# A change to a kernel

A Trainium2 kernel in raw Bass for eight cores. Each change is traced through the code before it is run; then its result is given, and at the end why.

## The inputs

From the reference program:

~~~python
kernel_name = 'mk_seq_preln_d2_jaxref_1024_0c33b2'
~~~

The reference program's inputs, by name, type and shape, before any split over the cores:

~~~text
L0_attn_x: float32 [8, 2048, 1024]
L0_attn_Wqkv: float32 [3072, 1024]
L0_attn_bqkv: float32 [3072]
L0_attn_Wo: float32 [1024, 1024]
L0_attn_bo: float32 [1024]
L0_ffn_W1: float32 [4096, 1024]
L0_ffn_b1: float32 [4096]
L0_ffn_W2: float32 [1024, 4096]
L0_ffn_b2: float32 [1024]
L1_attn_Wq: float32 [1024, 256]
L1_attn_Wk: float32 [1024, 256]
L1_attn_Wv: float32 [1024, 1024]
L1_attn_Wo: float32 [1024, 1024]
L1_ffn_w_gate: int32 [3072, 1024]
L1_ffn_w_up: int32 [3072, 1024]
L1_ffn_w_down: int32 [1024, 3072]
~~~

## The kernel

This version passes the check below. Parts that the changes do not touch are left out, as marked.

~~~python
import itertools
import math
from contextlib import ExitStack
import numpy as np
import concourse.bass as bass
import concourse.mybir as mybir
from concourse.bass_utils import run_bass_kernel_spmd
F32 = mybir.dt.float32
BF16 = mybir.dt.bfloat16
I32 = mybir.dt.int32
AF = mybir.ActivationFunctionType
AL = mybir.AluOpType
AX = mybir.AxisListType
D = 1024
NFC = 8
# ... lines 16 to 67 left out
def build_program(T=2048):
    NT = T // 512
# ... lines 70 to 74 left out
    NKT = T // 128
# ... lines 76 to 79 left out
    NB = 8 * NT
# ... lines 81 to 91 left out
        ("wg1", [6, 8, 128, 512], I32), ("wu1", [6, 8, 128, 512], I32),
        ("wd1", [8, 24, 128, 128], I32),
    ]:
        dram[nm] = nc.dram_tensor(nm, shp, dt, kind="ExternalInput").ap()
    dram["out"] = nc.dram_tensor("out", [128, NFC * T], F32, kind="ExternalOutput").ap()
    dram["w1b"] = nc.dram_tensor("w1b", [NFC, 128, FF], BF16, kind="Internal").ap()
    dram["w2b"] = nc.dram_tensor("w2b", [NK0, 128, D], BF16, kind="Internal").ap()
    dram["den"] = nc.dram_tensor("den", [NB, 1024], F32, kind="Internal").ap()
    dram["rden"] = nc.dram_tensor("rden", [NB, 1024], F32, kind="Internal").ap()
    def sem(name):
        return st.enter_context(nc.semaphore(name))
    def sbuf(name, shp, dt, stk=st):
        return stk.enter_context(nc.sbuf_tensor(name, shp, dt))
# ... lines 105 to 111 stand in the diff
    BQ = sbuf("BQ", [128, 8], F32)
    BQ8 = sbuf("BQ8", [128, 8], F32)
    BK = sbuf("BK", [128, 8], F32)
    BV = sbuf("BV", [128, 8], BF16)
    BO = sbuf("BO", [128, 8], F32)
    BO2 = sbuf("BO2", [128, 8], F32)
    B1 = sbuf("B1", [128, NK0], F32)
    B2 = sbuf("B2", [128, 8], F32)
    CB = sbuf("CB", [128, 3], F32)
    HMASK = sbuf("HMASK", [128, 8], F32)
    IOTA16 = sbuf("IOTA16", [128, 8], F32)
    NRED = sbuf("NRED", [128, 12], F32)
    MX2 = sbuf("MX2", [128, 2], F32)
    NEGC = [sbuf(f"NEGC{i}", [128, 1], F32) for i in range(2)]
    DT = [sbuf(f"DT{i}", [128, 8], F32) for i in range(2)]
# ... lines 127 to 136 stand in the diff
        return nc.alloc_sbuf_tensor_at(name, [128, cols], dt, offset=xo + off)
    R_Y, R_XL, R_P, R_TU, R_RB = 65536, 98816, 131584, 139776, 152064
    R_WSL, R_TMP, R_WTB, R_QS, R_WP, R_WV = 156160, 168448, 170496, 176640, 184832, 193024
    V0 = at("V0", NTT * 8 * 192, BF16, 0)
    QP = [at(f"QP{i}", T, BF16, 49152 + 4096 * i) for i in range(2)]
    KP = [at(f"KP{i}", T, BF16, 57344 + 4096 * i) for i in range(2)]
    Y = at("Y0", NFC * T, BF16, R_Y)
    XLN0 = at("XLN0", NFC * T, BF16, R_XL)
    P = [at(f"P{i}", 1024, BF16, R_P + 2048 * i) for i in range(4)]
    TU = [at(f"TU{i}", 1024, F32, R_TU + 4096 * i) for i in range(3)]
    RB = [at(f"RB{i}", 512, F32, R_RB + 2048 * i) for i in range(2)]
    WSL = [at(f"WSL{i}", 1024, F32, R_WSL + 4096 * i) for i in range(3)]
    TMP = at("TMP", 1024, BF16, R_TMP)
# ... lines 150 to 152 left out
    WQP = [at(f"WQP{i}", 1024, BF16, R_WP + 2048 * i) for i in range(2)]
    WKP = [at(f"WKP{i}", 1024, BF16, R_WP + 4096 + 2048 * i) for i in range(2)]
# ... lines 155 to 163 left out
    XL = [at(f"XL{i}", NFC * 512, BF16, R_XL + 8192 * i) for i in range(NT)]
    HID = at("HID", NK0 * 512, BF16, R_Y)
    W1S = [at(f"W1S{i}", NFC * 512, BF16, (R_QS, R_WP, R_WSL)[i]) for i in range(3)]
# ... lines 167 to 169 left out
    LU = [at(f"LU{i}", 512, F32, R_SM[i]) for i in range(2)]
    LM = [at(f"LM{i}", 512, BF16, R_SM[i] + 2048) for i in range(2)]
    LR = [at(f"LR{i}", 512, BF16, R_SM[i] + 3072) for i in range(2)]
    WQ1 = at("WQ1", 8 * 256, BF16, R_WV + 8192)
    WK1 = at("WK1", 8 * 256, BF16, R_WV + 12288)
    WV1 = [at(f"WV1{i}", NFC * 512, BF16, (R_TMP, R_QS)[i]) for i in range(2)]
    VW = NTT * 1040
    V1 = at("V1", VW, BF16, R_Y)
    K1 = at("K1", 2 * T, BF16, R_TU)
    Q1 = [at(f"Q1{i}", 4 * 512, BF16, R_TU + 8192 + 4096 * i) for i in range(NT)]
    Y1 = [at(f"Y1{i}", 8 * 512, BF16, R_WP + 8192 * i) for i in range(2)]
    WO1 = at("WO1", 8 * 1024, BF16, R_TMP)
    P1 = [at(f"PA{i}", 1024, BF16, R_WV + 8192 + 2048 * i) for i in range(4)]
# ... lines 183 to 188 stand in the diff
    WUS = [at(f"WUS{i}", NFC * 512, BF16, R_WP + 8192 * i) for i in range(2)]
    WDS = [at(f"WDS{i}", NK1 * 128, BF16, (R_TMP, R_QS)[i]) for i in range(2)]
    v5 = V0.rearrange("p (t r g d) -> p t r g d", t=NTT, r=8, g=3)
    def xs(c, tc):
        return X[:, c * T + tc * 512: c * T + tc * 512 + 512]
    def x0s(c, t0, n):
        return XLN0[:, c * T + t0: c * T + t0 + n]
    d_b = sem("d_b")
    d_bv = sem("d_bv")
    d_x = [sem(f"d_x{i}") for i in range(NT)]
    d_wqk = [sem("d_wqk0"), sem("d_wqk1")]
    d_wv = [sem("d_wv0"), sem("d_wv1")]
    c_one = sem("c_one")
# ... lines 202 to 217 left out
    def ev_q(e, dst, px, pr):
        return e.tensor_scalar(dst, px, 0.125, BQ8[:, pr:pr + 1], AL.mult, AL.add)
# ... lines 220 to 223 left out
    def bound(e):
        e.drain()
        e.reduce_max(NRED[:, 8:9], NRED[:, 0:4], axis=AX.X)
        e.reduce_max(NRED[:, 9:10], NRED[:, 4:8], axis=AX.X)
        e.drain()
        e.tensor_mul(MX2[0:1, 0:1], NRED[0:1, 8:9], NRED[0:1, 9:10])
        e.tensor_mul(MX2[64:65, 1:2], NRED[64:65, 8:9], NRED[64:65, 9:10])
        e.drain().then_inc(g_mx, 1)
# ... lines 232 to 238 left out
    with ExitStack() as ps:
# ... lines 240 to 243 left out
        def start_pool(e):
# ... lines 245 to 259 left out
            e.iota(IOTA[:, :], [[1, 128]], channel_multiplier=-1,
                   allow_small_or_imprecise_dtypes=True)
            e.iota(IOTA16[:, :], [[16, 8]], channel_multiplier=-1,
                   allow_small_or_imprecise_dtypes=True)
            e.drain()
            e.tensor_single_scalar(MASK[:, 0:128], IOTA[:, :], 0.0, AL.is_ge)
            e.memset(MASK[:, 128:512], 1.0)
# ... lines 267 to 273 left out
        def start_pe(e):
# ... lines 275 to 322 left out
            e.matmul(PKQ[:, 0:2], ONES_F[:, :], MX2[:, :], start=True, stop=True).then_inc(ag_mm, 1)
        def start_act(e):
# ... lines 325 to 331 left out
            for tc in range(NT):
# ... lines 333 to 340 left out
                e.drain()
# ... lines 342 to 347 left out
            e.drain()
            e.activation(NRED[:, 11:12], NRED[:, 10:11], AF.Exp, scale=0.5)
            e.drain()
            e.activation(NEGC[0][:, :], NRED[:, 11:12], AF.Copy, scale=-1.0)
            e.drain()
        def start_dve(e):
            e.memset(ONES_F[:, :], 1.0)
            e.memset(ONES_M[:, :], 1.0 / 1024.0)
            e.memset(BLK[:, :], 0.0)
            e.drain()
# ... lines 358 to 362 left out
            e.drain().then_inc(c_one, 1)
# ... lines 364 to 369 left out
            def keys(tc):
                if tc == 0:
                    e.wait_ge(d_b, 16 * 5)
                    e.tensor_scalar_mul(BQ8[:, :], BQ[:, :], 0.125)
                    e.drain()
# ... lines 375 to 379 left out
            for tc in range(NT):
# ... lines 381 to 387 left out
                e.tensor_sub(xl, xb, MB[b][:, :].unsqueeze(1).broadcast_to([128, NFC, 512]))
                e.drain()
                e.wait_ge(l_r, tc + 1)
                e.tensor_mul(xl, xl, RR[b][:, :].unsqueeze(1).broadcast_to([128, NFC, 512])
# ... lines 392 to 395 left out
            e.drain()
            e.tensor_mul(KS[:, :], KP[0][:, :], KP[0][:, :]).then_inc(n_sq, 1)
            e.tensor_mul(QS[:, :], QP[0][:, :], QP[0][:, :]).then_inc(n_sq, 1)
            for j in range(8):
                e.wait_ge(an_mm, j + 1)
                e.reduce_max(NRED[:, j:j + 1], PKQ[:, (j % 2) * 512:(j % 2) * 512 + 512],
                             axis=AX.X).then_inc(an_ev, 1)
            bound(e)
            e.wait_ge(ag_mm, 1)
            e.reduce_max(NRED[:, 10:11], PKQ[:, 0:2], axis=AX.X)
            e.drain().then_inc(g_mx, 1)
# ... lines 407 to 439 left out
    y_app = sem("y_app")
    d_w1 = [sem(f"d_w1_{i}") for i in range(3)]
    d_w2 = [sem(f"d_w2_{i}") for i in range(3)]
    f_mm = sem("f_mm")
    f_gel = sem("f_gel")
    d_mm = sem("d_mm")
    d_ev = sem("d_ev")
    d_qk1 = sem("d_qk1")
    d_wv1 = [sem("d_wv1_0"), sem("d_wv1_1")]
    j_mm = sem("j_mm")
    j_act = sem("j_act")
    j_dve = sem("j_dve")
# ... lines 452 to 457 stand in the diff
    d_rs1 = sem("d_rs1")
# ... lines 459 to 464 stand in the diff
    u_rc = sem("u_rc")
    u_nrm = sem("u_nrm")
    u_mm = sem("u_mm")
    u_add = sem("u_add")
    d_gu = [sem("d_gu0"), sem("d_gu1")]
    d_wd = [sem("d_wd0"), sem("d_wd1")]
    g_mm = sem("g_mm")
    up_mm = sem("up_mm")
    g_sil = sem("g_sil")
    g_h = sem("g_h")
    n_mm = sem("n_mm")
    n_add = sem("n_add")
    NSTEP = NB * NKT
    FILL = []
    nv = 0
    for b in range(NB):
        pr, qc = divmod(b, NT)
        row = []
        if pr < 7:
            row = [[("K", 0), ("K", 1), ("K", 2)], [("K", 3), ("Q", 0), ("Q", 1)],
                   [("NK", 0), ("Q", 2), ("NK", 1), ("Q", 3), ("NK", 2), ("NK", 3)],
                   [("NQ", 0), ("NQ", 1), ("NQ", 2), ("NQ", 3), ("GB", 0)]][qc]
        if b in (7, 23):
            row = [("T", b // 16)] + row
        if pr < 4:
            for place_v in ((), (), (5,), (1, 3, 6))[qc]:
# ... lines 491 to 495 left out
    FBASE = [sum(len(r) for r in FILL[:b]) for b in range(NB + 1)]
    PIECES = [(5, 5, 5, 5, 5, 5, 2, 7, 7, 7, 7, 7, 7, 7, 7, 8)[b % 16] for b in range(NB)]
    SLABS = []
    for b in range(NB):
        steps = sum(PIECES[b - b % 16:b])
        SLABS.append(64 * (b // 16) + min(steps, 32) + max(0, steps - 32) // 2)
    SIZE = {"K": 8, "Q": 8, "V": 8, "NK": 1, "NQ": 1, "GB": 4, "T": 1, "B": 64}
    def fills_of(pair):
        return FBASE[NT * pair]
    with ExitStack() as ps:
        S = psum("S", [128, 2048], F32, ps)
        G = [psum("G0", [128, 1024], F32, ps), psum("G1", [128, 1024], F32, ps)]
# ... lines 508 to 513 left out
        def norm_bufs(k):
            late = 1 if k in (8, 9) else 0
            own = 1 if k >= 8 else 0
            pool = G[late]
            return (XL[k % 4], LSQ[late], LU[own], LM[own], LR[own], pool[:, 0:512], pool[:, 512:1024])
        def x_done(e, k):
            e.wait_ge((o_ev, d_ev, u_add)[k // 4], 8 * (k % 4 + 1))
        def cast(e, k, h):
            xv = X.rearrange("p (c t) -> p c t", c=NFC)[:, 4 * h:4 * h + 4, (k % 4) * 512:(k % 4) * 512 + 512]
            xl = XL[k % 4].rearrange("p (c t) -> p c t", c=NFC)[:, 4 * h:4 * h + 4, :]
# ... lines 524 to 527 left out
        def norm_pe(e, k):
            xl, sq, u, m, r, pm, pe2 = norm_bufs(k)
            e.wait_ge(y_cast, 2 * (k + 1))
            if k == 0:
                e.wait_ge(po_ev, NB)
# ... lines 533 to 546 left out
        def norm_act(e, k):
# ... lines 548 to 562 left out
            e.drain()
            e.activation(r[:, :], u[:, :], AF.Exp, scale=-0.5).then_inc(y_r, 1)
            yield
        def norm_dve(e, k):
# ... lines 567 to 584 left out
            for h in range(2):
                e.tensor_sub(x3[:, 4 * h:4 * h + 4, :], x3[:, 4 * h:4 * h + 4, :],
                             m[:, :].unsqueeze(1).broadcast_to([128, 4, 512]))
                yield
            e.drain()
            e.wait_ge(y_r, k + 1)
            for h in range(2):
                e.tensor_mul(x3[:, 4 * h:4 * h + 4, :], x3[:, 4 * h:4 * h + 4, :],
                             r[:, :].unsqueeze(1).broadcast_to([128, 4, 512])).then_inc(y_app, 1)
                yield
        def attn_pe(e):
            def scores(i):
                b, kt = divmod(i, NKT)
                pr, qc = divmod(b, NT)
                if i >= 2:
                    e.wait_ge(s_exp, i - 1)
                if qc == 0 and kt == 0 and pr > 0:
                    e.wait_ge(f_ev, FBASE[b - 2] + 4)
                for aa in range(2):
                    m = e.matmul(S[:, (i % 2) * 1024 + aa * 512: (i % 2) * 1024 + aa * 512 + 512],
                                 KP[pr % 2][64 * aa:64 * aa + 64, kt * 128:(kt + 1) * 128],
                                 QP[pr % 2][64 * aa:64 * aa + 64, qc * 512:(qc + 1) * 512],
                                 start=True, stop=True)
                m.then_inc(s_s, 1)
            def values(i):
                b, kt = divmod(i, NKT)
                pr = b // NT
                e.wait_ge(s_exp, i + 1)
                if kt == 0:
# ... lines 614 to 617 left out
                for aa in range(2):
                    v0 = kt * 8 * 192 + pr * 192 + 64 * aa
                    m = e.matmul(G[b % 2][:, aa * 512:(aa + 1) * 512], V0[:, v0:v0 + 128],
                                 P[i % 4][:, aa * 512:(aa + 1) * 512],
                                 start=(kt == 0), stop=(kt == NKT - 1))
                m.then_inc(s_pv, 1)
            def fill(b):
                nx = b // NT + 1
                pool = G[(b + 1) % 2]
                if b > 0:
                    e.wait_ge(po_ev, b)
                for j, (kind, a) in enumerate(FILL[b]):
# ... lines 630 to 643 left out
                    elif kind == "V":
# ... lines 645 to 652 left out
                    elif kind in ("NK", "NQ"):
# ... lines 654 to 657 left out
                    elif kind == "GB":
# ... lines 659 to 661 left out
                        e.matmul(px[:, 0:2], ONES_F[:, :], MX2[:, :],
                                 start=True, stop=True).then_inc(af_mm, 1)
                    elif kind == "T":
                        e.wait_ge(t_tot, a + 1)
                        e.matmul(px[:, 0:1], ONES_F[:, :], RS1[:, :],
# ... lines 667 to 681 left out
            for b in range(NB):
                pieces = fill(b) if FILL[b] else iter(())
                total = sum(SIZE[k] for k, _ in FILL[b])
                done = 0
                for kt in range(NKT):
                    i = b * NKT + kt
# ... lines 688 to 690 left out
                    want = min(total, max(total * (kt - 2) // 12, kt - 2)) if kt < 14 else total
                    while done < want:
                        next(pieces)
# ... lines 694 to 696 left out
        def attn_act(e):
            for i in range(NSTEP):
                b, kt = divmod(i, NKT)
                pr, qc = divmod(b, NT)
# ... lines 701 to 703 left out
                e.activation(P[i % 4][:, :], S[:, (i % 2) * 1024:(i % 2) * 1024 + 1024], AF.Exp,
                             bias=NEGC[pr % 2][:, 0:1]).then_inc(s_exp, 1)
                if qc == NT - 1 and kt == NKT - 1 and pr < 7:
                    e.wait_ge(g_mx, 2 * (pr + 2))
                    e.activation(NRED[:, 10:11], NRED[:, 10:11], AF.Ln)
                    e.drain()
                    e.activation(NRED[:, 11:12], NRED[:, 10:11], AF.Exp, scale=0.5)
                    e.drain()
                    e.activation(NEGC[(pr + 1) % 2][:, :], NRED[:, 11:12], AF.Copy, scale=-1.0)
                    e.drain()
        def attn_dve(e):
            def ternary():
                for w in range(2):
                    for s in range(32):
                        n = w * 64 + s
                        e.wait_ge(d_sl[n % 3], 16 * (n // 3 + 1))
                        e.reduce_sum(RACC[:, s:s + 1], WSL[n % 3][:, :], axis=AX.X,
                                     apply_absolute_value=True).then_inc(t_sum, 1)
                        if s == 31:
                            e.drain()
                            e.reduce_sum(RS1[:, 0:1], RACC[:, 0:32], axis=AX.X)
                            e.drain().then_inc(t_tot, 1)
                        yield
                    for s in range(32):
# ... lines 728 to 732 left out
                        e.tensor_single_scalar(TMP[:, :], WSL[n % 3][:, :], THRV[:, 1:2], AL.is_lt)
                        yield
                        e.drain()
                        e.scalar_tensor_tensor(WTB[m % 3][:, :], WSL[n % 3][:, :], THRV[:, 0:1],
                                               TMP[:, :], AL.is_gt, AL.subtract)
                        e.drain().then_inc(t_cmp, 1)
                        yield
            tern = ternary()
            def take_out(b):
                e.wait_ge(s_pv, (b + 1) * NKT)
                e.tensor_copy(TU[b % 3][:, :], G[b % 2][:, :]).then_inc(po_ev, 1)
# ... lines 744 to 746 left out
            def normalize(b):
                pr, qc = divmod(b, NT)
                y0 = pr * T + qc * 512
# ... lines 750 to 753 left out
                e.drain()
            def take_fill(b, j):
                kind, a = FILL[b][j]
                nx = b // NT + 1
                pool = G[(b + 1) % 2]
                px = pool[:, (j % 2) * 512:(j % 2) * 512 + 512]
                e.wait_ge(af_mm, FBASE[b] + j + 1)
                if kind == "K":
                    ev_k(e, KP[nx % 2][:, a * 512:(a + 1) * 512], px, nx).then_inc(f_ev, 1)
                    if a == NT - 1:
                        e.drain()
                        e.tensor_mul(KS[:, :], KP[nx % 2][:, :], KP[nx % 2][:, :]).then_inc(n_sq, 1)
                elif kind == "Q":
                    ev_q(e, QP[nx % 2][:, a * 512:(a + 1) * 512], px, nx).then_inc(f_ev, 1)
                    if a == NT - 1:
                        e.drain()
                        e.tensor_mul(QS[:, :], QP[nx % 2][:, :], QP[nx % 2][:, :]).then_inc(n_sq, 1)
                elif kind == "V":
                    e.tensor_copy(ev_v(a, 1), px.rearrange("p (r g d) -> p r g d", r=4, g=2)
                                  ).then_inc(f_ev, 1)
                elif kind == "NK":
                    e.reduce_max(NRED[:, a:a + 1], px, axis=AX.X).then_inc(f_ev, 1)
                elif kind == "NQ":
                    e.reduce_max(NRED[:, 4 + a:5 + a], px, axis=AX.X).then_inc(f_ev, 1)
                    if a == 3:
                        bound(e)
                elif kind == "GB":
                    e.reduce_max(NRED[:, 10:11], px[:, 0:2], axis=AX.X).then_inc(f_ev, 1)
                    e.drain().then_inc(g_mx, 1)
                elif kind == "T":
                    e.tensor_scalar(THRV[:, 0:1], px[:, 0:1], 1.0 / (32 * 128.0 * 1024.0), 1e-8,
                                    AL.mult, AL.max).then_inc(f_ev, 1)
                    e.drain()
                    e.tensor_scalar_mul(THRV[:, 0:1], THRV[:, 0:1], 0.5)
                    e.drain()
                    e.tensor_scalar_mul(THRV[:, 1:2], THRV[:, 0:1], -1.0)
                    e.drain()
                else:
                    e.tensor_add(BO2[:, :], px[:, 0:8], BO[:, :]).then_inc(f_ev, 1)
                    e.drain()
            for b in range(NB):
# ... lines 795 to 803 left out
                for j in range(gaps):
# ... lines 805 to 807 left out
                    while done < PIECES[b] * (j + 1) // gaps:
                        next(tern, None)
# ... lines 810 to 814 left out
            def residual(tc, fc):
# ... lines 816 to 819 left out
                e.scalar_tensor_tensor(xs(fc, tc), S[:, (g % 4) * 512:(g % 4) * 512 + 512],
                                       BO2[:, fc:fc + 1], xs(fc, tc), AL.add, AL.add
                                       ).then_inc(o_ev, 1)
            take_out(NB - 1)
            normalize(NB - 3)
            reciprocals(NB - 2)
            for tc in range(NT):
                norm = norm_dve(e, tc - 1) if tc > 0 else iter(())
                for fc in range(NFC):
                    residual(tc, fc)
                    if (tc, fc) == (0, 3):
                        reciprocals(NB - 1)
                    elif (tc, fc) == (0, 5):
                        normalize(NB - 2)
                    elif (tc, fc) == (1, 2):
                        normalize(NB - 1)
                    if fc in (0, 1, 4, 5, 6, 7):
                        next(norm, None)
                for _ in norm:
                    pass
        def attn_pool(e):
            e.tensor_single_scalar(HMASK[:, :], IOTA16[:, :], 0.0, AL.is_le)
            e.tensor_single_scalar(IOTA16[:, :], IOTA16[:, :], -16.0, AL.is_gt)
            e.drain()
            e.tensor_mul(HMASK[:, :], HMASK[:, :], IOTA16[:, :]).then_inc(c_msk, 1)
            def load_slab(n):
                w, r = divmod(n, 64)
# ... lines 847 to 849 left out
            for n in range(128):
# ... lines 851 to 856 left out
                w, r = divmod(n, 64)
# ... lines 858 to 865 left out
            for tc in range(NT):
                if tc == 0:
                    e.wait_ge(s_pv, NSTEP)
                elif tc == 2:
                    e.wait_ge(s_nrm, NB)
                e.dma_start(X.rearrange("p (c t) -> p c t", c=NFC)[:, :, tc * 512:(tc + 1) * 512],
                            dram["x"].rearrange("p (c t) -> p c t", c=NFC)[
                                :, :, tc * 512:(tc + 1) * 512]).then_inc(d_xr[tc], 16)
        def attn_sp(e):
# ... lines 875 to 885 left out
            for b in range(NB):
# ... lines 887 to 894 left out
            back(NB - 1)
        def wo0_pe(e):
            for g in range(NFC * NT):
                tc, fc = divmod(g, NFC)
# ... lines 899 to 901 left out
                if fc == 0:
                    e.wait_ge(s_nrm, NB - NT + tc + 1)
                if g >= 4:
                    e.wait_ge(o_ev, g - 3)
                elif g == 0:
                    e.wait_ge(s_exp, NSTEP)
                for c in range(NFC):
                    m = e.matmul(S[:, (g % 4) * 512:(g % 4) * 512 + 512],
# ... lines 910 to 919 left out
        def ffn0_pe(e):
            for tc in range(NT):
                e.wait_ge(y_app, 2 * (tc + 1))
                for i in range(NK0):
# ... lines 924 to 934 left out
                    for c in range(NFC):
                        m = e.matmul(S[:, (g % 4) * 512:(g % 4) * 512 + 512],
                                     W1S[n % 3][:, c * 512 + (i % 4) * 128: c * 512 + (i % 4) * 128 + 128],
                                     XL[tc][:, c * 512:(c + 1) * 512],
# ... lines 939 to 941 left out
                for dcc in range(NFC):
                    n = NFC * tc + dcc
                    e.wait_ge(d_w2[n % 3], 16 * (n // 3 + 1))
                    if n >= 2:
                        e.wait_ge(d_ev, n - 1)
                    for k in range(NK0):
                        m = e.matmul(G[1][:, (n % 2) * 512:(n % 2) * 512 + 512],
# ... lines 949 to 952 left out
        def ffn0_act(e):
            for tc in range(NT):
                norm = norm_act(e, 3 + tc)
                for i in range(NK0):
                    g = NK0 * tc + i
                    e.wait_ge(f_mm, g + 1)
                    e.activation(HID[:, i * 512:(i + 1) * 512], S[:, (g % 4) * 512:(g % 4) * 512 + 512],
                                 AF.Gelu, bias=B1[:, i:i + 1]).then_inc(f_gel, 1)
                    if i in (2, 4, 12, 14):
                        next(norm)
        def ffn0_dve(e):
            for tc in range(NT):
                for _ in norm_dve(e, 3 + tc):
                    pass
                for dcc in range(NFC):
                    n = NFC * tc + dcc
                    e.wait_ge(d_mm, n + 1)
                    e.scalar_tensor_tensor(xs(dcc, tc), G[1][:, (n % 2) * 512:(n % 2) * 512 + 512],
                                           B2[:, dcc:dcc + 1], xs(dcc, tc), AL.add, AL.add
                                           ).then_inc(d_ev, 1)
        def ffn0_sp(e):
# ... lines 974 to 982 left out
            e.wait_ge(f_ev, FBASE[NB])
            for n in range(3):
                load_w1(n)
            e.wait_ge(s_nrm, NB)
# ... lines 987 to 1003 left out
        def qkv1_pe(e):
            e.wait_ge(d_qk1, 32)
            for g in range(12 * NT):
                tc, j = divmod(g, 12)
                px = S[:, (g % 4) * 512:(g % 4) * 512 + 512]
# ... lines 1009 to 1012 left out
                elif g >= 4:
                    e.wait_ge((j_act, j_dve)[g % 2], (g - 4) // 2 + 1)
                if g in (4, 5):
                    e.wait_ge(d_wv1[g - 4], 16)
                for c in range(NFC):
                    if j < 4:
                        W = (WK1, WQ1)[j % 2]
                        m = e.matmul(px, W[:, c * 256 + (j // 2) * 128: c * 256 + (j // 2) * 128 + 128],
                                     XL[tc][:, c * 512:(c + 1) * 512],
                                     start=(c == 0), stop=(c == NFC - 1))
                    else:
                        x0 = c * 512 + ((j - 4) // 2) * 128
                        m = e.matmul(px, XL[tc][:, x0:x0 + 128], WV1[j % 2][:, c * 512:(c + 1) * 512],
                                     start=(c == 0), stop=(c == NFC - 1))
                m.then_inc(j_mm, 1)
# ... lines 1028 to 1041 stand in the diff
            return bass.AP(V1[:, 0:64].tensor, v0, [[VW, 128], [130, 4], [66, 2], [1, 64]])
        def v1_psum(px):
            return px.rearrange("p (r g d) -> p r g d", r=4, g=2)
        def qkv1_act(e):
            norm = norm_act(e, 7)
            for g in range(0, 12 * NT, 2):
                tc, j = divmod(g, 12)
                px = S[:, (g % 4) * 512:(g % 4) * 512 + 512]
                e.wait_ge(j_mm, g + 1)
                if j < 4:
                    k0 = (j // 2) * T + tc * 512
                    e.activation(K1[:, k0:k0 + 512], px, AF.Copy).then_inc(j_act, 1)
                else:
                    e.activation(v1_tile(g), v1_psum(px), AF.Copy).then_inc(j_act, 1)
                if g in (2, 4, 14, 16):
# ... lines 1057 to 1072 stand in the diff
                e.wait_ge(j_mm, g + 1)
                if j < 4:
                    for s in range(2):
                        q0 = (2 * s + j // 2) * 512
                        i = e.tensor_scalar_mul(Q1[tc][:, q0:q0 + 512], px, QM[:, s:s + 1])
                    i.then_inc(j_dve, 1)
                else:
# ... lines 1080 to 1104 stand in the diff
        def pieces_by(b, k):
            n = FIRST[b + 1] - FIRST[b]
            total = 16 if b in SUMS else 8 * len(OGRP[b])
            return -(-total * max(0, k - 2) // max(1, n - 3))
        def v1_weights(tt, p, aa):
            v0 = tt * 1040 + p * 130 + 2 * aa
            return V1[:, v0:v0 + 128]
        def project(e, px, tc, fc):
            for c in range(NFC):
                m = e.matmul(px, WO1[:, c * 1024 + fc * 128: c * 1024 + fc * 128 + 128],
                             Y1[tc % 2][:, c * 512:(c + 1) * 512],
                             start=(c == 0), stop=(c == NFC - 1))
                if c < NFC - 1:
                    yield
            m.then_inc(u_mm, 1)
            yield
        def att1_pe(e):
            def scores(i):
                b, kt = STEP[i]
                qc, p = divmod(b, 8)
                t, s = p // 4, p % 2
# ... lines 1126 to 1132 stand in the diff
                                 K1[r:r + 32, t * T + kt * 128: t * T + kt * 128 + 128],
                                 Q1[qc][r:r + 32, q0 + off:q0 + 512], start=True, stop=True)
                m.then_inc(u_s, 1)
            def values(i):
                b, kt = STEP[i]
                qc, p = divmod(b, 8)
                off = max(0, kt - 4 * qc) * 128
# ... lines 1140 to 1146 stand in the diff
                        e.wait_ge(u_add, 8 * ((b - 1) // 8 - 1) + OGRP[b - 1][-1] + 1)
                    elif b - 1 in SUMS:
                        e.wait_ge(y_w, SUMS[b - 1] + 1)
                for aa in range(2):
                    m = e.matmul(G[b % 2][:, aa * 512 + off:(aa + 1) * 512], v1_weights(kt, p, aa),
                                 P1[i % 4][:, aa * 512 + off:(aa + 1) * 512],
                                 start=(kt == 0), stop=(kt == 4 * qc + 3))
# ... lines 1154 to 1159 stand in the diff
                for j, fc in enumerate(OGRP[b]):
                    if j == 0:
                        e.wait_ge(u_po, b)
                    if b == 11 and j == 0:
                        e.wait_ge(d_wo1, 16)
                    if fc == 0:
                        e.wait_ge(u_nrm, 8 * (b // 8))
                    yield from project(e, pool[:, j * 512:(j + 1) * 512], b // 8 - 1, fc)
            e.wait_ge(j_act, 6 * NT)
            e.wait_ge(j_dve, 6 * NT)
            e.wait_ge(y_w, 8)
            scores(0)
            scores(1)
            for b in range(NB):
                pieces = fill(b)
                done = 0
                for k in range(FIRST[b + 1] - FIRST[b]):
                    i = FIRST[b] + k
                    if i + 2 < len(STEP):
                        scores(i + 2)
                    if i > 0:
                        values(i - 1)
                    while done < pieces_by(b, k):
                        next(pieces)
                        done += 1
                for _ in pieces:
                    pass
            values(len(STEP) - 1)
        def att1_act(e):
# ... lines 1189 to 1194 stand in the diff
                e.activation(
                    P1[i % 4].rearrange("p (a f) -> p a f", a=2)[:, :, off:512],
                    S[:, (i % 2) * 1024:(i % 2) * 1024 + 1024].rearrange(
                        "p (a f) -> p a f", a=2)[:, :, off:512],
                    AF.Square, bias=CB[:, 1:2]).then_inc(u_sq, 1)
# ... lines 1200 to 1217 stand in the diff
        def normalize1(e, b):
            qc, p = divmod(b, 8)
            y = Y1[qc % 2]
            if p == 0 and qc >= 2:
                e.wait_ge(u_mm, 8 * (qc - 1))
            e.wait_ge(d_rb1[b % 2], 32 * (b // 2 + 1))
            e.tensor_mul(y[0:64, p * 512:(p + 1) * 512], TU1[b % 3][0:64, 0:512], RB1[b % 2][0:64, :])
            e.tensor_mul(y[64:128, p * 512:(p + 1) * 512], TU1[b % 3][64:128, 512:1024],
                         RB1[b % 2][64:128, :]).then_inc(u_nrm, 1)
            e.drain()
        def residual1(e, px, tc, fc):
            e.wait_ge(u_mm, 8 * tc + fc + 1)
            e.tensor_add(xs(fc, tc), px, xs(fc, tc)).then_inc(u_add, 1)
# ... lines 1231 to 1273 stand in the diff
            normalize1(e, NB - 3)
            reciprocals1(e, NB - 2)
        def att1_sp(e):
            def back(b):
                e.wait_ge(u_rc, b + 1)
                e.dma_start(dram["rden"][b].rearrange("(p f) -> p f", f=8), DT1[b % 2][:, :]
                            ).then_inc(d_rs1, 16)
                e.wait_ge(d_rs1, 16 * (b + 1))
                if b >= 2:
                    e.wait_ge(u_nrm, b - 1)
                e.dma_start(RB1[b % 2][0:64, :], dram["rden"][b, 0:512].partition_broadcast(64)
                            ).then_inc(d_rb1[b % 2], 16)
                e.dma_start(RB1[b % 2][64:128, :], dram["rden"][b, 512:1024].partition_broadcast(64)
                            ).then_inc(d_rb1[b % 2], 16)
            for b in range(NB):
                e.wait_ge(u_po, b + 1)
                e.dma_start(dram["den"][b:b + 1, 0:512], TU1[b % 3][64:65, 0:512]).then_inc(d_dn1, 16)
                e.dma_start(dram["den"][b:b + 1, 512:1024], TU1[b % 3][63:64, 512:1024]
                            ).then_inc(d_dn1, 16)
                e.wait_ge(d_dn1, 32 * (b + 1))
                e.dma_start(DT1[b % 2][:, :], dram["den"][b].rearrange("(p f) -> p f", f=8)
                            ).then_inc(d_dt1[b % 2], 16)
                if b >= 1:
                    back(b - 1)
            back(NB - 1)
# ... lines 1299 to 1305 stand in the diff
                    fidx, col = divmod(i, 2)
                    n = 6 * tch + fidx // 4
                    if i % 8 == 0:
                        e.wait_ge(d_gu[n % 2], 32 * (n // 2 + 1))
                    if i < 2:
                        e.wait_ge(y_app, 2 * (8 + 2 * tch + col + 1))
                    if g > 1:
                        e.wait_ge(g_h, g - 1)
                    f0 = (fidx % 4) * 128
                    for W, bank, done in ((WGS, g % 2, g_mm), (WUS, 2 + g % 2, up_mm)):
                        for c in range(NFC):
                            m = e.matmul(S[:, bank * 512:(bank + 1) * 512],
                                         W[n % 2][:, c * 512 + f0: c * 512 + f0 + 128],
                                         XL[2 * tch + col][:, c * 512:(c + 1) * 512],
                                         start=(c == 0), stop=(c == NFC - 1))
                        m.then_inc(done, 1)
                    if g == 4:
                        e.wait_ge(u_po, NB)
                        e.wait_ge(u_nrm, NB)
                        for fc in range(NFC):
                            if fc >= 2:
                                e.wait_ge(u_add, 24 + fc - 1)
                            for _ in project(e, G[1][:, (fc % 2) * 512:(fc % 2) * 512 + 512], NT - 1, fc):
                                pass
                    elif g in (10, 22):
# ... lines 1331 to 1333 left out
                for q in range(16):
# ... lines 1335 to 1339 left out
                    elif n >= 2:
                        e.wait_ge(n_add, n - 1)
                    for k in range(NK1):
                        m = e.matmul(G[1][:, (n % 2) * 512:(n % 2) * 512 + 512],
# ... lines 1344 to 1347 left out
        def ffn1_act(e):
            norms = {10: norm_act(e, 10), 11: norm_act(e, 11)}
            for g in range(2 * NGU):
# ... lines 1351 to 1353 left out
                e.activation(SGT[:, :], S[:, (g % 2) * 512:(g % 2) * 512 + 512], AF.Silu,
                             scale=Q127).then_inc(g_sil, 1)
                if g in (6, 7, 11, 13):
                    next(norms[10])
                elif g in (18, 19, 23, 25):
                    next(norms[11])
        def ffn1_dve(e):
            norms = {10: norm_dve(e, 10), 11: norm_dve(e, 11)}
            for tch in range(2):
                for i in range(NGU):
                    g = NGU * tch + i
                    fidx, col = divmod(i, 2)
                    e.wait_ge(g_sil, g + 1)
                    e.wait_ge(up_mm, g + 1)
                    e.tensor_mul(HH[fidx][:, col * 512:(col + 1) * 512], SGT[:, :],
                                 S[:, (2 + g % 2) * 512:(2 + g % 2) * 512 + 512]).then_inc(g_h, 1)
                    if g == 1:
                        reciprocals1(e, NB - 1)
                        normalize1(e, NB - 2)
                    elif g == 3:
                        normalize1(e, NB - 1)
                    elif g == 4:
                        for fc in range(NFC):
                            residual1(e, G[1][:, (fc % 2) * 512:(fc % 2) * 512 + 512], NT - 1, fc)
                    elif g in (7, 8, 11, 12, 13, 14, 15):
                        next(norms[10])
                    elif g in (19, 20, 23, 24, 25, 26, 27):
                        next(norms[11])
                for q in range(16):
                    n = 16 * tch + q
                    dcc, col = divmod(q, 2)
                    xv = xs(dcc, 2 * tch + col)
                    e.wait_ge(n_mm, n + 1)
                    e.scalar_tensor_tensor(xv, G[1][:, (n % 2) * 512:(n % 2) * 512 + 512], Q127 * Q127,
                                           xv, AL.mult, AL.add).then_inc(n_add, 1)
        def ffn1_sp(e):
            for n in range(32):
                tch, q = divmod(n, 16)
                dcc, col = divmod(q, 2)
                o0 = dcc * T + (2 * tch + col) * 512
                e.wait_ge(n_add, n + 1)
                e.dma_start(dram["out"][:, o0:o0 + 512], xs(dcc, 2 * tch + col)).then_inc(d_out, 16)
            e.wait_ge(d_out, 16 * 32)
        def later_pool(e):
# ... lines 1398 to 1403 stand in the diff
                if hf == 1:
                    e.wait_ge(f_mm, NK0 * NT)
                e.dma_start(WV1[hf].rearrange("p (c f) -> p c f", f=512),
                            dram["wv1"].rearrange("p (c f) -> p c f", f=1024)[
                                :, :, hf * 512:(hf + 1) * 512]).then_inc(d_wv1[hf], 16)
            e.wait_ge(j_pre, 1)
            e.dma_start(WO1[:, :], dram["wo1"]).then_inc(d_wo1, 16)
            def load_g(n):
                e.dma_start(WGS[n % 2].rearrange("p (c f) -> p c f", f=512),
                            dram["wg1"][n % 6].rearrange("c p f -> p c f")).then_inc(d_gu[n % 2], 16)
            def load_u(n):
                e.dma_start(WUS[n % 2].rearrange("p (c f) -> p c f", f=512),
# ... lines 1416 to 1419 left out
            e.wait_ge(u_pv, FIRST[24])
# ... lines 1421 to 1423 left out
            e.wait_ge(u_nrm, NB)
# ... lines 1425 to 1491 left out
~~~

## The check

Each version is built for the chip and then run in the instruction-level simulator with its race detector on. The run must end, and the outputs must be finite and agree with the reference within bounds. A version can fail by a data race, a semaphore race, a deadlock, NaN or inf, wrong values, a read of memory that it has not written, or a refusal by the build. The simulator fills memory that was never written with NaN and refuses most reads of bytes that still belong to an earlier tile.

## Change 1, to the kernel above

~~~diff
--- before.py
+++ after.py
@@ -105,7 +105,6 @@
     def psum(name, shp, dt, stk):
         return stk.enter_context(nc.psum_tensor(name, shp, dt))
     d_out = sem("d_out")
-    ONES_F = sbuf("ONES_F", [128, 128], F32)
     ONES_M = sbuf("ONES_M", [128, 128], BF16)
     BLK = sbuf("BLK", [128, 128], BF16)
     MASK = sbuf("MASK", [128, 512], BF16)
@@ -127,10 +126,8 @@
     RACC = sbuf("RACC", [128, 32], F32)
     RS1 = sbuf("RS1", [128, 1], F32)
     THRV = sbuf("THRV", [128, 2], F32)
-    QM = sbuf("QM", [128, 2], F32)
-    XS = sbuf("XS", [128, 24], F32)
-    XSB = sbuf("XSB", [128, 24], BF16)
-    PRE = [sbuf(f"PRE{i}", [128, 24], F32) for i in range(2)]
+    PRE = sbuf("PRE", [128, 256], F32)
+    ONES_F = PRE[:, 0:128]
     X = sbuf("X", [128, NFC * T], F32)
     xo = nc.sbuf_base - 4 * NFC * T
     def at(name, cols, dt, off):
@@ -183,6 +180,10 @@
     TU1 = [at(f"TV{i}", 1024, F32, (R_P, R_P + 4096, R_XL + 2 * 8192)[i]) for i in range(3)]
     RB1 = [at(f"RC{i}", 512, F32, R_WSL + 8192 + 2048 * i) for i in range(2)]
     DT1 = DT
+    XS = at("XS", 128, F32, R_WP)
+    XSB = at("XSB", 128, BF16, R_WP + 512)
+    XS3 = at("XS3", 32, F32, R_WP + 768)
+    QM = at("QM", 2, F32, R_WP + 896)
     HH = [at(f"HH{i}", 1024, BF16, 2048 * i + (R_Y if i < 16 else R_TU - 32768 if i < 20
                                               else R_WV + 8192 - 40960)) for i in range(NK1)]
     WGS = [at(f"WGS{i}", NFC * 512, BF16, (R_TU + 12288, R_TU + 20480)[i]) for i in range(2)]
@@ -452,6 +453,8 @@
     j_one = sem("j_one")
     j_xs = sem("j_xs")
     j_pre = sem("j_pre")
+    j_cnt = sem("j_cnt")
+    j_prc = sem("j_prc")
     d_wo1 = sem("d_wo1")
     d_dn1 = sem("d_dn1")
     d_dt1 = [sem("d_dt1_0"), sem("d_dt1_1")]
@@ -459,6 +462,7 @@
     d_rb1 = [sem("d_rb1_0"), sem("d_rb1_1")]
     u_s = sem("u_s")
     u_sq = sem("u_sq")
+    u_sqd = sem("u_sqd")
     u_msk = sem("u_msk")
     u_pv = sem("u_pv")
     u_po = sem("u_po")
@@ -1028,14 +1032,6 @@
                 if g == 11:
                     for _ in norm_pe(e, 7):
                         pass
-            e.wait_ge(j_xs, 1)
-            e.wait_ge(d_ev, NFC * NT)
-            for p in range(8):
-                for c in range(NFC):
-                    w0 = c * 512 + (p % 4) * 128
-                    m = e.matmul(G[1][:, p * 3:p * 3 + 3], WV1[p // 4][:, w0:w0 + 128],
-                                 XSB[:, c * 3:c * 3 + 3], start=(c == 0), stop=(c == NFC - 1))
-            m.then_inc(j_pre, 1)
         def v1_tile(g):
             tc, j = divmod(g, 12)
             v0 = (4 * tc + (j - 4) // 2) * 1040 + (j % 2) * 520
@@ -1057,16 +1053,13 @@
                     next(norm)
         def qkv1_dve(e):
             e.memset(V1.rearrange("p (n f) -> p n f", f=130)[:, :, 64:66], 1.0)
-            for i in range(3):
-                e.memset(PRE[0].rearrange("p (r q) -> p r q", q=3)[64:128, :, i:i + 1], 512.0 * (i + 1))
-                e.memset(PRE[1].rearrange("p (r q) -> p r q", q=3)[0:64, :, i:i + 1], 512.0 * (i + 1))
             e.wait_ge(c_msk, 1)
             e.reduce_sum(QM[:, :], HMASK.rearrange("p (r s) -> p s r", s=2), axis=AX.X)
             e.drain()
             e.tensor_scalar_mul(QM[:, :], QM[:, :], 0.25)
             e.drain()
             norm = norm_dve(e, 7)
-            xsv = XS.rearrange("p (c q) -> p c q", q=3)
+            xsv = XS.rearrange("p (c q t) -> p c q t", q=4, t=4)
             for g in range(1, 12 * NT, 2):
                 tc, j = divmod(g, 12)
                 px = S[:, (g % 4) * 512:(g % 4) * 512 + 512]
@@ -1080,25 +1073,43 @@
                     e.tensor_copy(v1_tile(g), v1_psum(px)).then_inc(j_dve, 1)
                 if g in (5, 7, 15, 17, 19, 21, 23):
                     next(norm)
-                elif g in (11, 25, 35):
-                    i = (11, 25, 35).index(g)
-                    e.reduce_sum(xsv[:, :, i], XL[i].rearrange("p (c t) -> p c t", c=NFC), axis=AX.X)
-                elif g == 37:
+                elif g in (9, 11, 25, 27, 31, 33, 37, 39):
+                    i, h = divmod((9, 11, 25, 27, 31, 33, 37, 39).index(g), 2)
+                    e.reduce_sum(xsv[:, 4 * h:4 * h + 4, i, :],
+                                 XL[i][:, 2048 * h:2048 * h + 2048].rearrange(
+                                     "p (c t k) -> p c t k", c=4, t=4), axis=AX.X)
+                elif g == 41:
                     e.drain()
-                    e.tensor_add(xsv[:, :, 1], xsv[:, :, 1], xsv[:, :, 0])
+                    e.tensor_copy(XS3[:, :], xsv[:, :, :, 3])
+                    for t in range(1, 4):
+                        e.drain()
+                        e.tensor_add(xsv[:, :, :, t], xsv[:, :, :, t], xsv[:, :, :, t - 1])
                     e.drain()
-                    e.tensor_add(xsv[:, :, 2], xsv[:, :, 2], xsv[:, :, 1])
+                    xs3 = XS3.rearrange("p (c q) -> p c q", q=4)
+                    e.tensor_add(xs3, xs3, xsv[:, :, :, 3])
+                    for q in range(1, 3):
+                        e.drain()
+                        e.tensor_add(xs3[:, :, q], xs3[:, :, q], xs3[:, :, q - 1])
                     e.drain()
-                    e.tensor_copy(XSB[:, :], XS[:, :]).then_inc(j_xs, 1)
-            e.wait_ge(j_pre, 1)
-            e.tensor_copy(PRE[0][0:64, :], G[1][0:64, 0:24])
-            e.tensor_copy(PRE[1][64:128, :], G[1][64:128, 0:24])
-            e.drain()
+                    xbv = XSB.rearrange("p (c q t) -> p c q t", q=4, t=4)
+                    e.memset(xbv[:, :, 0, 0], 0.0)
+                    e.tensor_copy(xbv[:, :, 1:4, 0], xs3[:, :, 0:3])
+                    e.tensor_copy(xbv[:, :, 0, 1:4], xsv[:, :, 0, 0:3])
+                    for t in range(1, 4):
+                        i = e.tensor_add(xbv[:, :, 1:4, t], xsv[:, :, 1:4, t - 1], xs3[:, :, 0:3])
+                    e.drain().then_inc(j_xs, 1)
         STEP = []
         for b in range(NB):
             for kt in range(4 * (b // 8) + 4):
                 STEP.append((b, kt))
         FIRST = [STEP.index((b, 0)) for b in range(NB)] + [len(STEP)]
+        BYD = [kt % 4 == 3 and kt < 4 * (b // 8) for b, kt in STEP]
+        def squared(e, i):
+            if BYD[i]:
+                e.wait_ge(u_sqd, sum(BYD[:i + 1]))
+            else:
+                e.wait_ge(u_sq, i + 1 - sum(BYD[:i + 1]))
+        PREV = PRE.rearrange("p (r a t) -> p r a t", r=8, a=2)
         OGRP = [[] if b < 8 or b % 8 < 3 else
                 ([0, 1], [2, 3], [4, 5], [6], [7])[b % 8 - 3] for b in range(NB)]
         SUMS = {18: 8, 26: 9}
@@ -1126,7 +1137,7 @@
                 off = max(0, kt - 4 * qc) * 128
                 q0 = (2 * s + t) * 512
                 if i >= 2:
-                    e.wait_ge(u_sq, i - 1)
+                    squared(e, i - 2)
                 for aa in range(2):
                     r = row_a(p) + 64 * aa
                     m = e.matmul(S[:, (i % 2) * 1024 + aa * 512 + off: (i % 2) * 1024 + aa * 512 + 512],
@@ -1140,7 +1151,9 @@
                 if kt >= 4 * qc:
                     e.wait_ge(u_msk, 4 * b + kt - 4 * qc + 1)
                 else:
-                    e.wait_ge(u_sq, i + 1)
+                    squared(e, i)
+                if kt == 0 and b == 1:
+                    e.wait_ge(j_prc, 1)
                 if kt == 0 and b >= 2:
                     e.wait_ge(u_po, b - 1)
                     if OGRP[b - 1]:
@@ -1154,6 +1167,15 @@
                 m.then_inc(u_pv, 1)
             def fill(b):
                 pool = G[(b + 1) % 2]
+                if b == 0:
+                    e.wait_ge(j_xs, 1)
+                    e.wait_ge(d_ev, NFC * NT)
+                    for p in range(8):
+                        for c in range(NFC):
+                            w0 = c * 512 + (p % 4) * 128
+                            m = e.matmul(pool[:, p * 16:p * 16 + 16], WV1[p // 4][:, w0:w0 + 128],
+                                         XSB[:, c * 16:c * 16 + 16], start=(c == 0), stop=(c == NFC - 1))
+                    m.then_inc(j_pre, 1)
                 if b in SUMS:
                     e.wait_ge(u_po, b)
                     yield from norm_pe(e, SUMS[b])
@@ -1189,6 +1211,8 @@
             norm = iter(())
             for i, (b, kt) in enumerate(STEP):
                 off = max(0, kt - 4 * (b // 8)) * 128
+                if BYD[i]:
+                    continue
                 e.wait_ge(u_s, i + 1)
                 if i >= 4:
                     e.wait_ge(u_pv, i - 3)
@@ -1200,18 +1224,15 @@
                 if b in SUMS and i + 1 == FIRST[b + 1]:
                     norm = norm_act(e, SUMS[b])
                     next(norm)
-                elif b - 1 in SUMS and kt == 3:
+                elif b - 1 in SUMS and kt == 2:
                     next(norm)
         def take_out1(e, b):
             qc, p = divmod(b, 8)
             e.wait_ge(u_pv, FIRST[b + 1])
-            if qc == 0:
-                e.tensor_copy(TU1[b % 3][:, :], G[b % 2][:, :]).then_inc(u_po, 1)
-            else:
-                e.tensor_scalar_add(TU1[b % 3][:, 0:512], G[b % 2][:, 0:512],
-                                    PRE[0][:, 3 * p + qc - 1:3 * p + qc])
-                e.tensor_scalar_add(TU1[b % 3][:, 512:1024], G[b % 2][:, 512:1024],
-                                    PRE[1][:, 3 * p + qc - 1:3 * p + qc]).then_inc(u_po, 1)
+            e.tensor_tensor(TU1[b % 3].rearrange("p (a t k) -> p a t k", a=2, t=4),
+                            G[b % 2].rearrange("p (a t k) -> p a t k", a=2, t=4),
+                            PREV[:, p, :, 4 * qc:4 * qc + 4].unsqueeze(3).broadcast_to([128, 2, 4, 128]),
+                            AL.add).then_inc(u_po, 1)
         def reciprocals1(e, b):
             e.wait_ge(d_dt1[b % 2], 16 * (b // 2 + 1))
             e.reciprocal(DT1[b % 2][:, :], DT1[b % 2][:, :]).then_inc(u_rc, 1)
@@ -1231,43 +1252,57 @@
         def att1_dve(e):
             def mask(b, j):
                 i = FIRST[b] + 4 * (b // 8) + j
-                w = 512 - 128 * j
-                e.wait_ge(u_sq, i + 1)
-                pv = P1[i % 4].rearrange("p (a f) -> p a f", a=2)[:, :, 128 * j:512]
-                e.scalar_tensor_tensor(pv, pv, 1.0,
-                                       MASK[:, 0:w].unsqueeze(1).broadcast_to([128, 2, w]),
+                squared(e, i)
+                pv = P1[i % 4].rearrange("p (a f) -> p a f", a=2)[:, :, 128 * j:128 * j + 128]
+                e.scalar_tensor_tensor(pv, pv, 1.0, MASK[:, 0:128].unsqueeze(1).broadcast_to([128, 2, 128]),
                                        AL.add, AL.mult).then_inc(u_msk, 1)
+            def weights(b, c):
+                i = FIRST[b] + 4 * c + 3
+                e.wait_ge(u_s, i + 1)
+                e.wait_ge(u_pv, i - 3)
+                s = S[:, (i % 2) * 1024:(i % 2) * 1024 + 1024]
+                e.scalar_tensor_tensor(P1[i % 4][:, :], s, 2.0, s, AL.add, AL.mult).then_inc(u_sqd, 1)
+            for j in range(4):
+                mask(0, j)
+            e.wait_ge(j_cnt, 1)
+            e.wait_ge(j_pre, 1)
+            e.tensor_copy(PREV[0:64, :, 0, :], G[1][0:64, 0:128].rearrange("p (r t) -> p r t", t=16))
+            e.tensor_copy(PREV[64:128, :, 1, :], G[1][64:128, 0:128].rearrange("p (r t) -> p r t", t=16))
+            e.drain().then_inc(j_prc, 1)
             norm = iter(())
-            for b in range(NB):
-                if b >= 1:
-                    take_out1(e, b - 1)
-                if b < 8:
+            for b in range(1, NB):
+                qc = b // 8
+                take_out1(e, b - 1)
+                if qc == 0:
                     mask(b, 0)
-                if b >= 3:
-                    normalize1(e, b - 3)
-                if b < 8:
+                    if b >= 3:
+                        normalize1(e, b - 3)
                     mask(b, 1)
-                if b >= 2:
-                    reciprocals1(e, b - 2)
-                if b < 8:
+                    if b >= 2:
+                        reciprocals1(e, b - 2)
                     mask(b, 2)
                     mask(b, 3)
                     continue
+                weights(b, 0)
+                reciprocals1(e, b - 2)
+                normalize1(e, b - 3)
                 if b in (16, 24):
                     norm = norm_dve(e, 8 + (b - 16) // 8)
-                if b >= 16 and b % 8 in (0, 1, 3, 4):
-                    next(norm)
-                    next(norm)
                 n = FIRST[b + 1] - FIRST[b]
                 taken = 0
-                for k in range(2, n):
-                    if k > n - 4:
-                        mask(b, k - 1 - (n - 4))
+                sums = 2 if b >= 16 and b % 8 in (0, 1, 3, 4) else 0
+                for k in range(4, n):
+                    if k % 4 == 3 and k < 4 * qc:
+                        weights(b, k // 4)
+                    if k >= 4 * qc:
+                        mask(b, k - 4 * qc)
+                    if sums > 0:
+                        next(norm)
+                        sums -= 1
                     while taken < len(OGRP[b]) and pieces_by(b, k) >= 8 * (taken + 1):
                         residual1(e, G[(b + 1) % 2][:, taken * 512:(taken + 1) * 512], b // 8 - 1,
                                   OGRP[b][taken])
                         taken += 1
-                mask(b, 3)
                 if b in SUMS:
                     next(norm)
             take_out1(e, NB - 1)
@@ -1299,7 +1334,8 @@
         NGU = 48
         SGT = MASK
         def ffn1_pe(e):
-            e.wait_ge(u_sq, len(STEP))
+            squared(e, len(STEP) - 1)
+            squared(e, len(STEP) - 2)
             for tch in range(2):
                 for i in range(NGU):
                     g = NGU * tch + i
@@ -1398,6 +1434,8 @@
             e.wait_ge(o_mm, NFC * NT)
             e.dma_start(WQ1[:, :], dram["wq1"]).then_inc(d_qk1, 16)
             e.dma_start(WK1[:, :], dram["wk1"]).then_inc(d_qk1, 16)
+            e.iota(PRE[:, :], [[0, 16], [640, 4], [128, 4]], channel_multiplier=0,
+                   allow_small_or_imprecise_dtypes=True).then_inc(j_cnt, 1)
             for i in range(3):
                 e.wait_ge(d_st[i], 16 * (22, 21, 21)[i])
             for hf in range(2):
~~~

### Trace

1. The diff, in order:
 - `ONES_F` (512 B per partition) goes. `PRE` becomes one [128,256] F32 tensor, and `ONES_F` is its first 128 columns.
 - `QM`, `XS` (128 columns), `XSB` (128) and the new `XS3` (32) move to `R_WP`, bytes 0 to 903.
 - New semaphores: `j_cnt`, `j_prc`, `u_sqd`.
 - The prefix matmuls leave `qkv1_pe` for `fill(0)`, writing `G[1]` columns 0:128.
 - `qkv1_dve` sums `XL[0..3]` per 128-token tile and builds 16 prefixes per channel chunk.
 - `BYD` steps (kt%4==3, kt<4qc) move from ACT to DVE `weights`; the waits go through `squared`.
 - `take_out1` always adds `PREV`; `mask` covers only 128 columns.
 - Pool fills `PRE` by iota.

2. Space. Listed fixed tensors before X: 512+256+256+1024 for ONES_F, ONES_M, BLK, MASK. BQ to THRV come to 680. QM+XS+XSB+PRE come to 8+96+48+192=344. The old sum is 3072. The new one is 3072-856+1024=3240, or 3424 if each tensor is rounded up to 32 B. The largest printed offset end is R_WV+16384=209408. 209408+3424=212832, within about 208 KiB. It closes only barely on that count.

3. `ONES_F` alias: does the iota overwrite it while it is still needed? Printed readers are the PE matmuls in `start_pe` and in fills GB and T. Pool issues the iota after `e.wait_ge(o_mm, NFC * NT)`, which follows all of them in PE order. TensorE matmuls complete in program order by the Trainium skill's TensorE page. Closed.

4. `R_WP` reuse. `W1S[1]` is there, and the last slice n=31 uses slot 31%3=1. `qkv1_dve` writes QM only after `ffn0_dve` waited `d_mm` 32, which PE reaches after its last W1S read. `Y1[0]` overlays XS from `normalize1(e, 0)`, at b=3. By then DVE has waited `j_pre`, so PE has read XSB. `LSQ` and `R_SM` are set in left-out lines; nothing printed puts them at `R_WP`.

5. Sums. At g=9, i,h=0,0; at g=27, 1,1; at g=39, 3,1. `XL[3]` is read at g=37, after the norm's seventh `next` at g=23. The output `xsv[:, 4h:4h+4, i, :]` is [128,4,4], matching the reduced input. At g=41 each dependent step has a drain before it. One operand pair, `e.tensor_copy(XS3[:, :], xsv[:, :, :, 3])`, is [128,32] against [128,8,4]: 32 elements each in the same order. The Trainium skill does not say whether equal shapes are demanded, so a small doubt remains.

6. Arithmetic. ACT gives (s+1)^2 if CB column 1 holds 1, which the mask's extra 1 and the old counts fit. The wanted weight is s^2+2s+2, so an ACT tile lacks 1 per key. `weights` is meant to give (s+2)s, which lacks 2. A past chunk lacks 3*128+2*128=640 per count, and earlier diagonal tiles 128 each: iota `[640, 4], [128, 4]`. `XS3` is tile 3 plus the chunk total, cumulated over q, so it matches. For qc=3, t=2 the count is 1920+256=2176. Closed in intent.

7. `fill(0)`: OGRP[0] is empty, so `pieces_by` is 0 and the matmuls run in the final `for _ in pieces`, after scores(5) and values(2). DVE does four masks for b=0, waits `j_cnt` and `j_pre`, copies G[1], then increments `j_prc`. PE's first values into G[1] is step 4, b=1, kt=0, which waits `j_prc`. mask(0,3) needs scores(3), issued at i=1, so there is no cycle. WO1's load still waits `j_pre`. WAR on WV1 and bank order on G[1] are held.

8. `squared` counts. For b=8, FIRST=32, kt=3 is step 35: the first BYD, so u_sqd 1. Step 36 wants u_sq 37-1=36, and ACT has done 36 by then. `weights(8,0)` waits u_s 36 and u_pv 32, both available from PE iterations 0 and 1 of b=8.
 Middle case, b=19: values at kt 0 wait `y_w` 9, given by DVE's `next(norm)` at the end of b=18. `weights(19,0)` needs scores F+3, issued before values(F), and u_pv F, meaning values(F-1). It therefore does not wait for values(F). No cycle there.
 Last case, b=31: masks at k 12 to 15 replace the separate last mask, and pieces_by at k=15 is the full total. ACT's norm trigger moved to kt==2, which is not BYD. Closed.

9. Operands of the new DVE instruction: `s = S[:, (i % 2) * 1024:(i % 2) * 1024 + 1024]` and `e.scalar_tensor_tensor(P1[i % 4][:, :], s, 2.0, s, AL.add, AL.mult)`. S comes from `psum("S", [128, 2048], F32, ps)`. Are both tensor inputs in PSUM? Yes: in0 and in1 are the same PSUM slice, and 2.0 is an immediate. The PSUM page of the Trainium skill states that a VectorE instruction may take at most one tensor input from PSUM, and that the chip, given two, reads the second as zeros without an error. The pointer-scalar exception does not apply, since in1 is a full [128,1024] tensor. The printed older instructions keep one side in SBUF: `residual` pairs S with X, and the `HH` product pairs S with SGT.

10. Consequence. The operand pair breaks a hardware rule visible from memory spaces alone when the instruction is created. If it were run with the chip's behaviour, every BYD tile would be (s+2)*0=0 while PRE adds 2 per key, giving finite but wrong attention. The pattern is met in `weights` for every b from 8, whatever the schedule.

11. Other new operands. `take_out1` pairs PSUM G with SBUF PREV, three free dims: legal. The PREV copies have one PSUM input. `mask` has SBUF inputs starting at partition 0. The iota writes SBUF, legal for Pool; its top value 1920+384=2304 is exact in fp32.

12. Weighing: synchronization, counts and space close. The certain fault is the two-PSUM-input `scalar_tensor_tensor`; next, far smaller, is the copy shape in step 5. A rule on the operands' memory spaces is likely met first when the instruction is built, so a refusal is the leading forecast. Wrong values follow if the build lets it through and the simulator reads zeros; a pass remains only if both ignore the rule.

Verdict before the run: the build refuses it (chance of passing: 27 in 100).

### Result

The version was refused by the build.

~~~text
AssertionError: scalar_tensor_tensor: in0 and in1 cannot both be in PSUM; an instruction reads at most one non-scalar input from PSUM (copy one to SBUF first)
  line 1511, in build_program: blk.vector(all_dve)
  line 1498, in all_dve: att1_dve(e)
  line 1286, in att1_dve: weights(b, 0)
  line 1264, in weights: e.scalar_tensor_tensor(P1[i % 4][:, :], s, 2.0, s, AL.add, AL.mult).then_inc(u_sqd, 1)
~~~

## Trying a fix

Step 9 found this fault: at line 1264, in `weights`, in0 and in1 are both `s`, a slice of PSUM tensor `S`, which the message forbids. One input must come from SBUF; the tile's own `P1[i % 4]` is already reserved by the `u_pv` wait and needs no new space.

~~~diff
--- before.py
+++ after.py
@@ -1262,5 +1262,8 @@
                 e.wait_ge(u_pv, i - 3)
                 s = S[:, (i % 2) * 1024:(i % 2) * 1024 + 1024]
-                e.scalar_tensor_tensor(P1[i % 4][:, :], s, 2.0, s, AL.add, AL.mult).then_inc(u_sqd, 1)
+                e.tensor_copy(P1[i % 4][:, :], s)
+                e.drain()
+                e.scalar_tensor_tensor(P1[i % 4][:, :], s, 2.0, P1[i % 4][:, :],
+                                       AL.add, AL.mult).then_inc(u_sqd, 1)
             for j in range(4):
                 mask(0, j)
~~~

Each vector instruction now reads one PSUM tensor, the drain orders the copy before its reader, and only the final product raises `u_sqd`, so all counts stay. One factor is rounded to bf16 first, a relative error like that of the bf16 result. No space is added. The remaining risk is a hidden fault in the prefix sums, the reuse of `R_WP` or the unequal shapes of the `XS3` copy; a pass is likelier than not. Chance of passing: 75 in 100.

The patched version passed the check.

The run confirms that the patched version builds and agrees with the reference within the check's bounds; it was not run on a chip. The patch cures the fault for the check and keeps the DVE share, `BYD` and 640 per past chunk. It gives up the single-instruction form: each such tile takes a copy, a drain and a product, with one factor rounded to bf16. No other printed instruction needs mending.

## Why change 1 failed

A VectorE instruction may take at most one non-scalar input from PSUM, by the builder's assertion and by the PSUM page of the Trainium skill. Before the change ACT squared every tile with one PSUM input and `bias=CB[:, 1:2]`, so the limit was not met there. Written on DVE as the product in `weights`, the square's single input becomes two.

On a chip. The build refuses this version, so no program exists and nothing reaches a chip.

The trace in hindsight. The forecast was right, and step 9 decided it. Step 10 correctly tied the fault to every b from 8; its wrong values, zeros from the second PSUM read, were not run.

Step 5's shape doubt on `e.tensor_copy(XS3[:, :], xsv[:, :, :, 3])` is settled for the check: the patched version keeps that copy unchanged, builds and passes.

Step 6 rested on column 1 of `CB` holding 1, and step 4 partly on `LSQ` and `R_SM`, all set in left-out lines. The passing run agrees with both steps. The counts and orders of steps 7 and 8 are unchanged in the patched version, and the check found no race or deadlock in them.

To carry over. When work moves from ScalarE to a two-input VectorE instruction, check the memory of each tensor input: squaring a PSUM tile by passing it as both inputs exceeds the one PSUM input allowed.
